# Reordering of the software-pipelined projection stage: layer-norm front, root and back, the transposes, and the q/k projections across PE, ScalarE and VectorE

A Trainium2 kernel in raw Bass, reviewed for correctness before it was run.

## The reference

~~~python
import numpy as np
import jax
import jax.numpy as jnp
def _softmax(x, axis=-1):
    return jax.nn.softmax(x, axis=axis)
def _gelu(x):
    return jax.nn.gelu(x, approximate=True)
def _silu(x):
    return jax.nn.silu(x)
def _sigmoid(x):
    return jax.nn.sigmoid(x)
def _layernorm(x, axis=-1, eps=1e-05):
    m = jnp.mean(x, axis=axis, keepdims=True)
    v = jnp.var(x, axis=axis, keepdims=True)
    return (x - m) / jnp.sqrt(v + eps)
def _scatter_add(tgt, idx, src, axis=0):
    return tgt.at[idx].add(src)
def _segment_sum(src, seg, n):
    return jax.ops.segment_sum(src, seg, n)
kernel_name = 'mk_seq_preln_d1_jaxref_r4_96f8ed'
def setup_inputs(seed: int=0):
    np.random.seed(seed)
    _w = jnp.asarray
    def _L0_attn_setup():
        import jax, jax.numpy as jnp
        import numpy as np
        B, T, D = (2, 512, 256)
        H = 16
        HD = D // H
        WINDOW = 128
        N_GLOBAL = 1
        SCALE = 1.0 / np.sqrt(HD)
        def _attend_mask(T):
            idx = jnp.arange(T)
            dist = jnp.abs(idx[:, None] - idx[None, :])
            attend = dist <= WINDOW
            glb = idx < N_GLOBAL
            attend = attend | glb[:, None] | glb[None, :]
            return attend
        key = jax.random.key(seed)
        ks = jax.random.split(key, 5)
        scale_w = 1.0 / np.sqrt(D)
        return {'x': jax.random.normal(ks[0], (B, T, D), dtype=jnp.float32), 'Wq': jax.random.normal(ks[1], (D, D), dtype=jnp.float32) * scale_w, 'Wk': jax.random.normal(ks[2], (D, D), dtype=jnp.float32) * scale_w, 'Wv': jax.random.normal(ks[3], (D, D), dtype=jnp.float32) * scale_w, 'Wo': jax.random.normal(ks[4], (D, D), dtype=jnp.float32) * scale_w}
    _L0_attn_in = _L0_attn_setup()
    def _L0_ffn_setup():
        import jax, jax.numpy as jnp
        import numpy as np
        def _bitlinear(x, w_latent):
            scale = jax.lax.stop_gradient(jnp.clip(jnp.mean(jnp.abs(w_latent), axis=1, keepdims=True), 1e-05, None))
            tern = jnp.clip(jnp.round(w_latent / scale), -1.0, 1.0)
            w = w_latent + jax.lax.stop_gradient(tern - w_latent)
            return x @ (w * scale).T
        key = jax.random.key(seed)
        ks = jax.random.split(key, 6)
        dim, hidden, rank = (256, 1024, 16)
        B, S = (4, 1024)
        x = jax.random.normal(ks[0], (B, S, dim), dtype=jnp.float32)
        w_fc = 0.02 * jax.random.normal(ks[1], (hidden, dim), dtype=jnp.float32)
        w_proj = 0.02 * jax.random.normal(ks[2], (dim, hidden), dtype=jnp.float32)
        u = 0.02 * jax.random.normal(ks[3], (hidden, rank), dtype=jnp.float32)
        v = 0.02 * jax.random.normal(ks[4], (rank, dim), dtype=jnp.float32)
        fast_b = jax.random.normal(ks[5], (rank, rank), dtype=jnp.float32)
        gate = jnp.float32(0.05)
        return {'x': x, 'fast_b': fast_b, 'w_fc': w_fc, 'w_proj': w_proj, 'u': u, 'v': v, 'gate': gate}
    _L0_ffn_in = _L0_ffn_setup()
    _d = {'L0_attn_x': _L0_attn_in['x'], 'L0_attn_Wq': _L0_attn_in['Wq'], 'L0_attn_Wk': _L0_attn_in['Wk'], 'L0_attn_Wv': _L0_attn_in['Wv'], 'L0_attn_Wo': _L0_attn_in['Wo'], 'L0_ffn_fast_b': _L0_ffn_in['fast_b'], 'L0_ffn_w_fc': _L0_ffn_in['w_fc'], 'L0_ffn_w_proj': _L0_ffn_in['w_proj'], 'L0_ffn_u': _L0_ffn_in['u'], 'L0_ffn_v': _L0_ffn_in['v'], 'L0_ffn_gate': _L0_ffn_in['gate']}
    _x0 = _d['L0_attn_x']
    _d['L0_attn_x'] = jax.random.normal(jax.random.fold_in(jax.random.key(seed), 1), (4, 2048, 256), dtype=_x0.dtype)
    del _x0
    return _d
def reference(L0_attn_x, L0_attn_Wq, L0_attn_Wk, L0_attn_Wv, L0_attn_Wo, L0_ffn_fast_b, L0_ffn_w_fc, L0_ffn_w_proj, L0_ffn_u, L0_ffn_v, L0_ffn_gate):
    def _L0_attn_ref(x, Wq, Wk, Wv, Wo):
        import jax, jax.numpy as jnp
        import numpy as np
        B, T, D = (2, 512, 256)
        H = 16
        HD = D // H
        WINDOW = 128
        N_GLOBAL = 1
        SCALE = 1.0 / np.sqrt(HD)
        def _attend_mask(T):
            idx = jnp.arange(T)
            dist = jnp.abs(idx[:, None] - idx[None, :])
            attend = dist <= WINDOW
            glb = idx < N_GLOBAL
            attend = attend | glb[:, None] | glb[None, :]
            return attend
        Bb, Tt, Dd = x.shape
        q = (x @ Wq.T).reshape(Bb, Tt, H, HD).transpose(0, 2, 1, 3)
        k = (x @ Wk.T).reshape(Bb, Tt, H, HD).transpose(0, 2, 1, 3)
        v = (x @ Wv.T).reshape(Bb, Tt, H, HD).transpose(0, 2, 1, 3)
        attend = _attend_mask(Tt)
        logits = jnp.einsum('bhqd,bhkd->bhqk', q, k) * SCALE
        logits = jnp.where(attend[None, None, :, :], logits, -jnp.inf)
        weights = jax.nn.softmax(logits, axis=-1)
        weights = jnp.nan_to_num(weights)
        out = jnp.einsum('bhqk,bhkd->bhqd', weights, v)
        out = out.transpose(0, 2, 1, 3).reshape(Bb, Tt, Dd)
        return out @ Wo.T
    def _L0_ffn_ref(x, fast_b, w_fc, w_proj, u, v, gate):
        import jax, jax.numpy as jnp
        import numpy as np
        def _bitlinear(x, w_latent):
            scale = jax.lax.stop_gradient(jnp.clip(jnp.mean(jnp.abs(w_latent), axis=1, keepdims=True), 1e-05, None))
            tern = jnp.clip(jnp.round(w_latent / scale), -1.0, 1.0)
            w = w_latent + jax.lax.stop_gradient(tern - w_latent)
            return x @ (w * scale).T
        h = _bitlinear(x, w_fc) + gate * (x @ v.T @ fast_b.T @ u.T)
        r = jnp.maximum(h, 0.0)
        return _bitlinear(r * r, w_proj)
    x = L0_attn_x
    x = x + _L0_attn_ref(_layernorm(x, axis=-1), L0_attn_Wq, L0_attn_Wk, L0_attn_Wv, L0_attn_Wo)
    x = x + _L0_ffn_ref(_layernorm(x, axis=-1), L0_ffn_fast_b, L0_ffn_w_fc, L0_ffn_w_proj, L0_ffn_u, L0_ffn_v, L0_ffn_gate)
    return x
_drawn_inputs = setup_inputs
def setup_inputs(seed=0):
    import zlib
    import numpy as np
    out = dict(_drawn_inputs(seed))
    spreads = {}
    factors = {'L0_ffn_fast_b': 8.0, 'L0_ffn_u': 8.0, 'L0_ffn_v': 8.0}
    for name, (base, spread) in spreads.items():
        noise = np.random.default_rng([zlib.crc32(name.encode()), seed]).standard_normal(out[name].shape)
        drawn = base * np.exp(spread * noise) if base else spread * noise
        out[name] = jnp.asarray(drawn.astype(out[name].dtype))
    for name, factor in factors.items():
        out[name] = (out[name] * factor).astype(out[name].dtype)
    return out
~~~

## The kernel before

This version passed the check below.

Parts that the change does not touch are left out, as marked.

~~~python
from contextlib import ExitStack
import numpy as np
import concourse.bass as bass
from concourse import mybir
ACT = mybir.ActivationFunctionType
ALU = mybir.AluOpType
AX = mybir.AxisListType
F32 = mybir.dt.float32
F32R = mybir.dt.float32r
BF16 = mybir.dt.bfloat16
P = 128
B, T, D = 4, 2048, 256
H, HD = 16, 16
HID = 1024
RANK = 16
N = B * T
KT = D // P
GT = 512
TB = GT // P
G = N // GT
GB = T // GT
VW = HD + 1
VROW = H * VW
EPS = 1e-5
QSCALE = 1.0 / float(np.sqrt(HD))
NEG = -3.0e38
ROUND = 4
DMA = 16
HIGH, MID, LOW = 0, 1, 2
K_SLOTS = (HIGH, MID, LOW, HIGH, MID, HIGH)
Q_SLOTS = (HIGH, HIGH, HIGH, MID, MID, LOW)
SLOT_ROWS = len(K_SLOTS) * HD
SHIFT_ROWS = 3
NQ = 4
UPG = H // NQ
UNITS = G * UPG
UPB = GB * UPG
WIN = GT + 2 * P
class Group:
    def __init__(self, i, k):
        self.g = i * ROUND + k
        self.par, self.half = k % 2, i * (ROUND // 2) + k // 2
        self.ring, self.turn = k % 4, i * (ROUND // 4) + k // 4
def wait(eng, sem, value):
    if isinstance(value, int) and value <= 0:
        return
    eng.wait_ge(sem, value)
class Turn:
# ... lines 49 to 53 left out
    def wait(self, value):
        self.looped = self.looped or not isinstance(value, int)
        if self.looped and isinstance(value, int):
            self.eng.wait_ge(self.sem, value)
        else:
# ... lines 59 to 76 left out
class Norm:
    STEPS = 9
    def __init__(self, nc, ctx, name):
        def sb(n, shape):
            return ctx.enter_context(nc.sbuf_tensor(f"{name}_{n}", shape, F32))
# ... lines 82 to 89 left out
        self.s_step = ctx.enter_context(nc.semaphore(f"{name}_step"))
        self.s_sd = ctx.enter_context(nc.semaphore(f"{name}_sd"))
        self.s_back = ctx.enter_context(nc.semaphore(f"{name}_back"))
    def begin(self, v):
        self.stats_turn = Turn(v, self.s_step, f"{self.name}_stats_turn", 1, 3)
    def front(self, v, x, q):
        par, base = q.par, q.g * 3
        for t in range(TB):
# ... lines 98 to 105 left out
    def root(self, a, q):
        a.wait_ge(self.s_step, q.g * 3 + 3)
        a.activation(self.sd[:, q.par, :], self.ve[:, q.par, :], ACT.Sqrt).then_inc(self.s_sd, 1)
    def back(self, v, x, xn, q):
        par, base = q.par, q.g * 6
        v.wait_ge(self.s_sd, q.g + 1)
        v.reciprocal(self.r0[:], self.sd[:, par, :]).then_inc(self.s_back, 1)
        v.wait_ge(self.s_back, base + 1)
        v.tensor_tensor(self.t0[:], self.ve[:, par, :], self.r0[:], ALU.mult).then_inc(self.s_back, 1)
        v.wait_ge(self.s_back, base + 2)
        v.tensor_tensor(self.t0[:], self.t0[:], self.r0[:], ALU.mult).then_inc(self.s_back, 1)
        v.wait_ge(self.s_back, base + 3)
        v.tensor_scalar(self.t0[:], self.t0[:], -0.5, 1.5, ALU.mult, ALU.add).then_inc(self.s_back, 1)
        v.wait_ge(self.s_back, base + 4)
        v.tensor_tensor(self.rs[:], self.t0[:], self.r0[:], ALU.mult).then_inc(self.s_back, 1)
        v.wait_ge(self.s_back, base + 5)
        for t in range(TB):
            ins = v.tensor_scalar(xn[:, t, :], x[:, t, :], self.mv[:, par, t, 0:1], self.rs[:, t:t + 1],
                                  ALU.subtract, ALU.mult)
        ins.then_inc(self.s_back, 1)
    def done(self, q):
        return q.g * 6 + 6
def three_pass(pe, out, lhs_hi, lhs_lo, rhs_hi, rhs_lo):
# ... lines 129 to 134 left out
def stage_project(nc, x, weights, qk_dram, kf_dram, va_dram):
    with ExitStack() as ctx:
        def sb(name, shape, dt=F32):
            return ctx.enter_context(nc.sbuf_tensor(f"p_{name}", shape, dt))
        def sem(name):
            return ctx.enter_context(nc.semaphore(f"p_{name}"))
        ident = sb("ident", [P, P])
        w_in = sb("w_in", [P, 3, KT, D])
        wt_hi = sb("wt_hi", [P, 3, KT, D], F32R)
        wt_lo = sb("wt_lo", [P, 3, KT, D], F32R)
        xb = sb("x", [P, 4, TB, D])
        xn = sb("xn", [P, 2, TB, D])
        xt_hi = sb("xt_hi", [P, 2, KT, GT], F32R)
        xt_lo = sb("xt_lo", [P, 2, KT, GT], F32R)
        parts = sb("parts", [P, 2, 2 * KT, 3, GT], BF16)
        rest = sb("rest", [P, 2 * KT, GT])
        kf = sb("kf", [P, 2, KT, GT])
        va = sb("va", [P, 2, TB, H, VW])
        banks = [ctx.enter_context(nc.psum_tensor(f"p_bank{i}", [P, GT], F32)) for i in range(8)]
        t_bank, qk_bank, v_bank = banks[0:2], banks[2:6], banks[6:8]
        norm = Norm(nc, ctx, "n1")
        s_w, s_id, s_ones = sem("weights_in"), sem("ident"), sem("ones")
        s_wt, s_whi, s_wlo = sem("w_turned"), sem("w_hi"), sem("w_lo")
        s_x = [sem(f"x_in{i}") for i in range(4)]
        s_t, s_hi, s_lo = sem("turned"), sem("xt_hi"), sem("xt_lo")
        s_qk, s_v = sem("qk"), sem("v")
        s_kf, s_high, s_rest, s_mid, s_low, s_vout = (
            sem("kf"), sem("high"), sem("rest"), sem("mid"), sem("low"), sem("v_out"))
        s_out = [sem("out0"), sem("out1")]
        STORES = 8
        x_v = x.rearrange("b (g t p) d -> (b g) p t d", t=TB, p=P)
        LN, LT, LP = 1, 2, 3
        block = ctx.enter_context(nc.Block())
        @block.sync
        def _(sp):
            for w in range(3):
                sp.dma_start(w_in[:, w], weights[w].rearrange("(m p) k -> p m k", p=P)).then_inc(s_w, DMA)
            def body(at):
                if q := at(0):
                    wait(sp, norm.s_back, (q.g - 4) * 6 + 6)
                    sp.dma_start(xb[:, q.ring], x_v[bass.ds(q.g, 1)].rearrange("a p t d -> (a p) t d")
                                 ).then_inc(s_x[q.ring], DMA)
                if q := at(LP):
                    sp.wait_ge(s_kf, q.g * 2 + 2)
                    sp.wait_ge(s_low, q.g * 4 + 4)
                    cols = bass.ds(q.g * GT, GT)
                    for s in range(2):
                        for part in range(3):
                            sp.dma_start(qk_dram[s, part, :, cols].rearrange("(m p) t -> p m t", p=P),
                                         parts[:, q.par, KT * s:KT * s + KT, part, :]).then_inc(s_out[q.par], DMA)
                    sp.dma_start(kf_dram[:, cols].rearrange("(m p) t -> p m t", p=P),
                                 kf[:, q.par]).then_inc(s_out[q.par], DMA)
                    sp.wait_ge(s_vout, q.g * 2 + 2)
                    sp.dma_start(va_dram[cols, :].rearrange("(t p) n -> p t n", p=P),
                                 va[:, q.par].rearrange("p t h e -> p t (h e)")).then_inc(s_out[q.par], DMA)
            sweep(sp, body, LP)
            for par in range(2):
                sp.wait_ge(s_out[par], DMA * STORES * (G // 2))
        @block.gpsimd
        def _(pool):
            pool.memset(va[:, :, :, :, HD:VW], 1.0).then_inc(s_ones, 1)
            identity(pool, ident[:], s_id)
            def body(at):
                if q := at(LP):
                    for u in range(2 * KT):
                        pool.wait_ge(s_mid, q.g * 4 + u + 1)
                        pool.tensor_tensor(parts[:, q.par, u, LOW, :], rest[:, u, :],
                                           parts[:, q.par, u, MID, :], ALU.subtract).then_inc(s_low, 1)
            sweep(pool, body, LP)
        @block.tensor
        def _(pe):
            pe.wait_ge(s_id, 2)
            for w in range(3):
                pe.wait_ge(s_w, 3 * DMA)
                for k in range(KT):
                    for m in range(KT):
                        ins = pe.transpose(banks[w][:, k * D + m * P:k * D + m * P + P],
                                           w_in[:, w, m, k * P:k * P + P], ident[:])
                ins.then_inc(s_wt, 1)
            pe.wait_ge(s_wlo, 3)
            def body(at):
                if q := at(LT):
                    pe.wait_ge(norm.s_back, norm.done(q))
                    for k in range(KT):
                        wait(pe, s_lo, (q.g - 1) * KT + k + 1)
                        for t in range(TB):
                            ins = pe.transpose(t_bank[k][:, t * P:t * P + P],
                                               xn[:, q.par, t, k * P:k * P + P], ident[:])
                        ins.then_inc(s_t, 1)
                if q := at(LP):
                    pe.wait_ge(s_lo, q.g * KT + KT)
                    xh = [xt_hi[:, q.par, k, :] for k in range(KT)]
                    xl = [xt_lo[:, q.par, k, :] for k in range(KT)]
                    for u in range(2 * KT):
                        w, m = u // KT, (u % KT) * P
                        wait(pe, s_rest, (q.g - 1) * 4 + u + 1)
                        three_pass(pe, qk_bank[u][:], [wt_hi[:, w, k, m:m + P] for k in range(KT)],
                                   [wt_lo[:, w, k, m:m + P] for k in range(KT)], xh, xl).then_inc(s_qk, 1)
                    for c in range(2):
                        wait(pe, s_vout, (q.g - 1) * 2 + c + 1)
                        for t in range(2):
                            cut = slice((2 * c + t) * P, (2 * c + t + 1) * P)
                            ins = three_pass(pe, v_bank[c][:, t * D:t * D + D], [a[:, cut] for a in xh],
                                             [a[:, cut] for a in xl], [wt_hi[:, 2, k, :] for k in range(KT)],
                                             [wt_lo[:, 2, k, :] for k in range(KT)])
                        ins.then_inc(s_v, 1)
            sweep(pe, body, LP)
        @block.scalar
        def _(act):
            for w in range(3):
                act.wait_ge(s_wt, w + 1)
                act.activation(wt_hi[:, w].rearrange("p k n -> p (k n)"), banks[w][:], ACT.Copy).then_inc(s_whi, 1)
            def mid(q, u):
                act.wait_ge(s_rest, q.g * 4 + u + 1)
                act.activation(parts[:, q.par, u, MID, :], rest[:, u, :], ACT.Copy).then_inc(s_mid, 1)
            def body(at):
                if q := at(LN):
                    norm.root(act, q)
                if q := at(LT):
                    wait(act, s_v, (q.g - 2) * 2 + 2)
                    for k in range(KT):
                        act.wait_ge(s_t, q.g * KT + k + 1)
                        act.activation(xt_hi[:, q.par, k, :], t_bank[k][:], ACT.Copy).then_inc(s_hi, 1)
                if q := at(LP):
                    wait(act, s_out[q.par], q.half * DMA * STORES)
                    for u in range(2 * KT):
                        act.wait_ge(s_qk, q.g * 4 + u + 1)
                        if u >= KT:
                            act.activation(kf[:, q.par, u - KT, :], qk_bank[u][:], ACT.Copy).then_inc(s_kf, 1)
                        act.activation(parts[:, q.par, u, HIGH, :], qk_bank[u][:], ACT.Copy,
                                       scale=QSCALE if u < KT else 1.0).then_inc(s_high, 1)
                        if u:
                            mid(q, u - 1)
                    mid(q, 2 * KT - 1)
                    if isinstance(q.g, int) and q.g == 0:
                        act.wait_ge(s_ones, 1)
                    for c in range(2):
                        act.wait_ge(s_v, q.g * 2 + c + 1)
                        for t in range(2):
                            ins = act.activation(va[:, q.par, 2 * c + t, :, 0:HD],
                                                 v_bank[c][:, t * D:t * D + D].rearrange("p (h e) -> p h e", h=H),
                                                 ACT.Copy)
                        ins.then_inc(s_vout, 1)
            sweep(act, body, LP)
        @block.vector
        def _(dve):
            norm.begin(dve)
            for w in range(3):
                dve.wait_ge(s_whi, w + 1)
                dve.tensor_tensor(wt_lo[:, w].rearrange("p k n -> p (k n)"), banks[w][:],
                                  wt_hi[:, w].bitcast(F32).rearrange("p k n -> p (k n)"),
                                  ALU.subtract).then_inc(s_wlo, 1)
            def body(at):
                if q := at(LN):
                    dve.wait_ge(s_x[q.ring], (q.turn + 1) * DMA)
                    norm.front(dve, xb[:, q.ring], q)
                if q := at(LT):
                    for k in range(KT):
                        dve.wait_ge(s_hi, q.g * KT + k + 1)
                        dve.tensor_tensor(xt_lo[:, q.par, k, :], t_bank[k][:], xt_hi[:, q.par, k, :].bitcast(F32),
                                          ALU.subtract).then_inc(s_lo, 1)
                if q := at(LP):
                    for u in range(2 * KT):
                        dve.wait_ge(s_high, q.g * 4 + u + 1)
                        wait(dve, s_low, (q.g - 1) * 4 + u + 1)
                        dve.scalar_tensor_tensor(out=rest[:, u, :], in0=qk_bank[u][:],
                                                 scalar=QSCALE if u < KT else 1.0,
                                                 in1=parts[:, q.par, u, HIGH, :],
                                                 op0=ALU.mult, op1=ALU.subtract).then_inc(s_rest, 1)
                if q := at(LN):
                    wait(dve, s_t, (q.g - 2) * KT + KT)
                    norm.back(dve, xb[:, q.ring], xn[:, q.par], q)
            sweep(dve, body, LP)
class Unit:
    def __init__(self, b, i):
        self.i, self.gi, self.hq = i, i // UPG, i % UPG
        self.n = b * UPB + i
        self.g = b * GB + self.gi
        self.batch = b
        self.gpar = self.gi % 2
        self.ghalf = b * (GB // 2) + self.gi // 2
        self.upar = i % 2
        self.uhalf = b * (UPB // 2) + i // 2
def march(eng, body, lags):
    def step(b, i):
        def at(lag):
            j = i - lag
            if j >= 0:
                return Unit(b, j) if not isinstance(b, int) or b < B else None
            if isinstance(b, int) and b == 0:
                return None
            return Unit(b - 1, j + UPB)
        return at
    for i in range(UPB):
        body(step(0, i))
    with eng.Fori(1, B) as b:
        for i in range(UPB):
            body(step(b, i))
    for i in range(lags):
        body(step(B, i))
SCORE_TILES = ((0, 0, 1, 0, 3), (0, 3, -1, 0, 1),
               (1, 0, 0, 0, 2), (1, 2, 3, 2, 2),
               (2, 0, 4, 3, 1), (2, 1, 2, 1, 3))
HEAD_COLS = 3 * GT
CUT_LOW = ((0, 1), (6, 1), (8, 2))
CUT_HIGH = ((2, 2), (5, 1), (11, 1))
SUM_ORDER = (1, 2, 0, 3, -1, 4)
CHUNK = 2 * GT
CHUNKS = NQ * HEAD_COLS // CHUNK
TILES = NQ * TB
TURN_OF_TILE = tuple(j + 1 if j < 2 else j + 2 for j in range(TILES))
TURN_OF_M, TURN_OF_S = 0, 3
L_KEY0, L_MAX, L_SHIFT, L_SCORE, L_SUM, L_OUT = 2, 3, 4, 5, 6, 7
def in_group(gi, kb):
    return not (gi == 0 and kb == -1) and not (gi == GB - 1 and kb == TB)
def stage_attend(nc, qk_dram, va_dram, o_dram):
    with ExitStack() as ctx:
        def sb(name, shape, dt=F32):
            return ctx.enter_context(nc.sbuf_tensor(f"a_{name}", shape, dt))
        def sem(name):
            return ctx.enter_context(nc.semaphore(f"a_{name}"))
# ... lines 356 to 360 left out
        k0 = sb("k0", [P, H], BF16)
        ident = sb("ident", [P, P])
        band = sb("band", [P, 3 * P + 1], BF16)
        gate0 = sb("gate0", [P, NQ, TB])
# ... lines 365 to 377 left out
        score = [ctx.enter_context(nc.psum_tensor(f"a_score{i}", [P, CHUNK], F32)) for i in range(2)]
        sum_bank = [ctx.enter_context(nc.psum_tensor(f"a_sum{i}", [P, GT], F32)) for i in range(2)]
        turn = [ctx.enter_context(nc.psum_tensor(f"a_turn{i}", [P, GT], F32)) for i in range(2)]
        s_init, s_pool = sem("init"), sem("pool_init")
        s_load = [[sem(f"qk_in{g}{q}") for q in range(UPG)] for g in range(2)]
        s_v, s_v0 = [sem("v_in0"), sem("v_in1")], sem("v0_in")
        s_row = [sem("row0"), sem("row1")]
        s_k0 = sem("k0")
# ... lines 386 to 395 left out
        LOADS = 2 * len(K_SLOTS)
# ... lines 397 to 400 left out
        def _(sp):
            def body(at):
                if u := at(0):
# ... lines 404 to 408 left out
                    for s in range(len(K_SLOTS)):
# ... lines 410 to 413 left out
                        sp.dma_start(qw[u.gpar][u.hq][r, :, :],
                                     qk_dram[0, Q_SLOTS[s], h0 * HD:(h0 + NQ) * HD, queries]
                                     .rearrange("(h d) t -> d h t", d=HD)).then_inc(s_load[u.gpar][u.hq], DMA)
                if (u := at(L_MAX)) and u.hq == 0:
                    wait(sp, s_sum, (u.n - UPG * 2) + UPG)
                    lo, hi = window(u.gi)
                    sp.dma_start(vw[:, u.gpar, lo:hi, :],
                                 va_dram[bass.ds(u.g * GT + (lo - 1) * P, (hi - lo) * P), :]
                                 .rearrange("(w p) n -> p w n", p=P)).then_inc(s_v[u.gpar], DMA)
                if (u := at(L_SCORE)) and u.i == 0:
                    wait(sp, s_t0, u.n)
                    sp.dma_start(v0[:], va_dram[bass.ds(u.batch * T, 1), :].to_broadcast((P, VROW))
                                 ).then_inc(s_v0, DMA)
                if u := at(L_SHIFT):
                    sp.wait_ge(s_shift, u.n * 4 + 4)
                    for part in range(SHIFT_ROWS):
                        row = qw[u.gpar][u.hq][SLOT_ROWS + part:SLOT_ROWS + part + 1, :, :]
                        sp.dma_start(row.rearrange("s h (t q) -> s (h t) q", q=P),
                                     shift[:, u.upar, part, :]).then_inc(s_row[u.upar], DMA)
                if (u := at(L_OUT)) and u.hq == UPG - 1:
                    sp.wait_ge(s_o, u.n + 1)
                    sp.dma_start(o_dram[bass.ds(u.g * GT, GT), :].rearrange("(t p) d -> p t d", p=P),
# ... lines 436 to 440 left out
        def _(pool):
            identity(pool, ident[:], s_pool)
            pool.memset(band[:], 0.0).then_inc(s_pool, 1)
            pool.wait_ge(s_pool, 3)
# ... lines 445 to 484 left out
        def _(pe):
            pe.wait_ge(s_init, 5)
            pe.wait_ge(s_pool, 2)
            def body(at):
                um, ux, us, up, uo = at(L_SHIFT), at(L_MAX), at(L_SCORE), at(L_SUM), at(L_OUT)
                def bank_read(turn_no):
# ... lines 491 to 493 left out
                    elif turn_no == TURN_OF_M + 2:
                        if um:
                            pe.wait_ge(s_m_read, um.n + 1)
                    elif turn_no == TURN_OF_S + 2 and uo:
                        pe.wait_ge(s_s_read, uo.n + 1)
                    elif ux:
# ... lines 500 to 505 left out
                def maxima_turned():
                    if um:
                        pe.wait_ge(s_d0, um.n + 1)
                        bank_read(TURN_OF_M)
                        pe.transpose(turn[TURN_OF_M % 2][:, 0:P], mx[:, um.hq, :], ident[:]).then_inc(s_m, 1)
                def sums_turned():
                    if uo:
                        pe.wait_ge(s_sumout, uo.n + 1)
                        bank_read(TURN_OF_S)
                        for t in range(TB):
                            ins = pe.transpose(turn[TURN_OF_S % 2][:, t * P:t * P + P],
                                               sums[:, uo.upar, t * P:t * P + P], ident[:])
                        ins.then_inc(s_s, 1)
                def max_tile(j):
# ... lines 520 to 527 left out
                    bank_read(k)
                    lo = P if ux.gi == 0 and t == 0 else 0
                    hi = 2 * P if ux.gi == GB - 1 and t == TB - 1 else 3 * P
                    q, kk = qw[ux.gpar][ux.hq], kw[ux.gpar][ux.hq]
                    lhs = q[0:SLOT_ROWS, h, t * P:t * P + P]
                    pe.matmul(turn[k % 2][:, lo:hi], lhs, kk[0:SLOT_ROWS, h, t * P + lo:t * P + hi],
                              start=True, stop=True)
                    key = ux.hq * NQ + h
                    pe.matmul(turn[k % 2][:, hi:hi + 1], lhs, k0[0:SLOT_ROWS, key:key + 1],
                              start=True, stop=True).then_inc(s_tile, 1)
                def score_bank(n):
# ... lines 539 to 546 left out
                    q, kk = qw[us.gpar][us.hq], kw[us.gpar][us.hq]
                    tiles = [x for x in SCORE_TILES if x[0] == third and in_group(us.gi, x[2])]
                    for _, col, kb, qb, m in tiles:
                        ins = pe.matmul(
# ... lines 551 to 555 left out
                def sum_block(o):
# ... lines 557 to 559 left out
                    if o == 0:
                        pe.wait_ge(s_cut, up.n + 1)
                        wait(pe, s_sumout, up.n - 1)
                        if up.hq == 0:
                            pe.wait_ge(s_v[up.gpar], (up.ghalf + 1) * DMA)
                    last = [x for x in SUM_ORDER if in_group(up.gi, x)][-1]
                    if in_group(up.gi, kb):
# ... lines 567 to 593 left out
        def _(act):
            def body(at):
                if u := at(L_OUT):
                    act.wait_ge(s_sum, u.n + 1)
                    wait(act, s_s, u.n - 1)
                    act.activation(sums[:, u.upar, :], sum_bank[u.upar][:], ACT.Copy).then_inc(s_sumout, 1)
                us, ud = at(L_SCORE), at(L_SHIFT)
                for c in range(CHUNKS):
                    if us:
# ... lines 603 to 605 left out
                        act.activation(pe_w[:, us.upar, c * CHUNK:(c + 1) * CHUNK], score[c % 2][:], ACT.Exp
                                       ).then_inc(s_exp, 1)
                    if ud and c == 0:
                        act.wait_ge(s_d0, ud.n + 1)
                        wait(act, s_num, ud.n - 3)
# ... lines 611 to 614 left out
        def _(dve):
# ... lines 616 to 626 left out
            def body(at):
                um, ux, uo = at(L_SHIFT), at(L_MAX), at(L_OUT)
                if (u := at(L_KEY0)) and u.gi == 0:
                    wait(dve, s_tile_read, (u.n - UPG) * TILES + TILES)
                    dve.wait_ge(s_load[0][u.hq], (u.ghalf + 1) * LOADS * DMA)
                    dve.tensor_copy(k0[0:SLOT_ROWS, u.hq * NQ:u.hq * NQ + NQ],
                                    kw[0][u.hq][0:SLOT_ROWS, :, P]).then_inc(s_k0, 1)
                if um:
                    t_in = turn[TURN_OF_M % 2][0:TILES, 0:P]
                    high, mid, low = (shift[:, um.upar, part, :] for part in (HIGH, MID, LOW))
                    dve.wait_ge(s_m, um.n + 1)
                    wait(dve, s_row[um.upar], um.uhalf * DMA * SHIFT_ROWS)
                    dve.tensor_scalar(high, t_in, -1.0, None, ALU.mult).then_inc(s_shift, 1)
                    dve.wait_ge(s_shift, um.n * 4 + 1)
                    dve.scalar_tensor_tensor(out=neg[:, 0, :], in0=t_in, scalar=-1.0, in1=high,
                                             op0=ALU.mult, op1=ALU.subtract).then_inc(s_m_read, 1)
                    dve.wait_ge(s_m_read, um.n + 1)
                    dve.tensor_copy(mid, neg[:, 0, :]).then_inc(s_shift, 1)
                    dve.wait_ge(s_shift, um.n * 4 + 2)
                    dve.tensor_tensor(neg[:, 1, :], neg[:, 0, :], mid, ALU.subtract).then_inc(s_shift, 1)
                    dve.wait_ge(s_shift, um.n * 4 + 3)
                    dve.tensor_copy(low, neg[:, 1, :]).then_inc(s_shift, 1)
                for j in range(TILES):
                    if ux:
                        bank = turn[TURN_OF_TILE[j] % 2]
                        h, t = j // TB, j % TB
                        lo = P if ux.gi == 0 and t == 0 else 0
# ... lines 654 to 687 left out
def stage_row_zero(nc, qk_dram, kf_dram, va_dram, o_dram):
    CH = T // GT
    NB = T // P
    QR = 32
    RUN = 32
    with ExitStack() as ctx:
        def sb(name, shape, dt=F32):
            return ctx.enter_context(nc.sbuf_tensor(f"z_{name}", shape, dt))
        def sem(name):
            return ctx.enter_context(nc.semaphore(f"z_{name}"))
# ... lines 698 to 714 left out
        scores = ctx.enter_context(nc.psum_tensor("z_scores", [P, T], F32))
        turned = ctx.enter_context(nc.psum_tensor("z_turned", [P, 2, GT], F32))
        sums = ctx.enter_context(nc.psum_tensor("z_sums", [P, GT], F32))
        total = ctx.enter_context(nc.psum_tensor("z_total", [P, GT], F32))
# ... lines 719 to 724 left out
        def _(sp):
# ... lines 726 to 732 left out
            for b in range(B):
                sp.dma_start(va[:, b], va_dram[b * T:(b + 1) * T, :].rearrange("(n p) e -> p n e", p=P)
                             ).then_inc(s_v, DMA)
            sp.wait_ge(s_row, 1)
            sp.dma_start(o_dram[0:N:T, :], row[:].rearrange("b h e -> b (h e)")).then_inc(s_out, DMA)
            sp.wait_ge(s_out, DMA)
        @block.gpsimd
        def _(pool):
# ... lines 741 to 746 left out
            for b in range(B):
                pool.affine_select(out=own[:], in_=own[:], compare_op=ALU.not_equal, fill=1.0, base=-QR * b,
                                   pattern=[[-1, H], [0, VW]], channel_multiplier=1).then_inc(s_pool, 1)
                pool.wait_ge(s_pool, count[1] + 2 + b)
            pool.memset(ident[:], 1.0).then_inc(s_pool, 1)
            pool.wait_ge(s_pool, count[1] + 6)
            pool.affine_select(out=ident[:], in_=ident[:], compare_op=ALU.is_equal, fill=0.0, base=0,
                               pattern=[[-1, P]], channel_multiplier=1).then_inc(s_pool, 1)
            assert count[1] + 7 == 3 * (KT + 1) + 7
        POOL_DONE = 3 * (KT + 1) + 7
# ... lines 757 to 790 left out
        def _(pe):
# ... lines 792 to 800 left out
            for n in range(NB // TB):
# ... lines 802 to 805 left out
                ins.then_inc(s_turn, 1)
            pe.wait_ge(s_v, B * DMA)
            pe.wait_ge(s_wt, NB // TB)
            for n in range(NB):
# ... lines 810 to 816 left out
def stage_feed(nc, x, o_dram, wo, fast_b, w_fc, w_proj, u, v, gate, out):
    MH = HID // P
    with ExitStack() as ctx:
        def sb(name, shape, dt=F32):
            return ctx.enter_context(nc.sbuf_tensor(f"f_{name}", shape, dt))
        def sem(name):
            return ctx.enter_context(nc.semaphore(f"f_{name}"))
# ... lines 824 to 849 left out
        banks = [ctx.enter_context(nc.psum_tensor(f"f_bank{i}", [P, GT], F32)) for i in range(8)]
# ... lines 851 to 864 left out
        WEIGHTS = 7
        block = ctx.enter_context(nc.Block())
        LA, LX, LF, LB = 1, 2, 3, 4
        @block.sync
        def _(sp):
# ... lines 870 to 879 left out
            def body(at):
                if q := at(LB):
                    sp.wait_ge(s_fin, q.g * KT + KT)
                    sp.dma_start(out_v[bass.ds(q.g, 1)].rearrange("a p t d -> (a p) t d"), xb[:, q.ring]
                                 ).then_inc(s_out[q.ring], DMA)
                if q := at(0):
                    wait(sp, s_ot, (q.g - 2) * KT + KT)
                    sp.dma_start(ob[:, q.par], o_dram[bass.ds(q.g * GT, GT), :]
                                 .rearrange("(t p) d -> p t d", p=P)).then_inc(s_o[q.par], DMA)
                    wait(sp, s_out[q.ring], q.turn * DMA)
                    sp.dma_start(xb[:, q.ring], x_v[bass.ds(q.g, 1)].rearrange("a p t d -> (a p) t d")
                                 ).then_inc(s_x[q.ring], DMA)
            sweep(sp, body, LB)
            for i in range(4):
# ... lines 894 to 907 left out
        def _(pe):
# ... lines 909 to 914 left out
            ins.then_inc(s_pt, 1)
            pe.transpose(banks[1][:, 0:P], u_in[:].rearrange("p m r -> p (m r)"), ident[:]).then_inc(s_pt, 1)
            pe.wait_ge(s_prep, 1)
            pe.matmul(banks[2][:, 0:D], fb_rep[:].rearrange("a m b -> a (m b)"), v_in[:],
# ... lines 919 to 944 left out
            def body(at):
                qa, qx, qf, qb = at(LA), at(LX), at(LF), at(LB)
                def back():
                    if not qb:
                        return
                    pe.wait_ge(s_yc, qb.g * KT + KT)
                    for c in range(2):
                        if qf:
                            pe.wait_ge(s_lo, qf.g * KT + c + 1)
                        wait(pe, s_fin, qb.g * KT)
                        for t in range(2):
                            for m in range(KT):
                                ins = pe.transpose(t_bank[c][:, t * D + m * P:t * D + m * P + P],
                                                   yt[:, m, (2 * c + t) * P:(2 * c + t + 1) * P], ident[:])
                        ins.then_inc(s_back, 1)
                def turn_o():
                    if not qa:
                        return
                    pe.wait_ge(s_o[qa.par], (qa.half + 1) * DMA)
                    for k in range(KT):
                        if qb:
                            pe.wait_ge(s_fin, qb.g * KT + k + 1)
                        else:
                            wait(pe, s_lo, (qa.g - 2) * KT + k + 1)
                            wait(pe, s_otc, (qa.g - 1) * KT + k + 1)
                        for t in range(TB):
# ... lines 971 to 973 left out
                def turn_norm():
                    if not qx:
                        return
                    pe.wait_ge(norm.s_back, norm.done(qx))
                    for k in range(KT):
                        if qa:
# ... lines 980 to 997 left out
                def hidden(j):
                    if not qf:
                        return
                    if j == 0:
                        pe.wait_ge(s_lo, qf.g * KT + KT)
                    wait(pe, s_r, qf.g * MH + j - 1)
                    three_pass(pe, h_bank[j % 2][:], [w1_hi[:, k, j * P:j * P + P] for k in range(KT)],
                               [w1_lo[:, k, j * P:j * P + P] for k in range(KT)],
                               [xt_hi[:, qf.par, k, :] for k in range(KT)],
                               [xt_lo[:, qf.par, k, :] for k in range(KT)]).then_inc(s_h, 1)
                def output(j):
                    if not qf:
# ... lines 1010 to 1031 left out
        def _(act):
            act.wait_ge(s_pt, 1)
            act.activation(wo_t[:].rearrange("p k n -> p (k n)"), banks[0][:], ACT.Copy).then_inc(s_pc, 1)
            act.wait_ge(s_pt, 2)
            act.activation(u_t[:], banks[1][:, 0:P], ACT.Copy).then_inc(s_pc, 1)
            act.wait_ge(s_pc, 2)
            for m in range(MH):
                act.activation(u_m[:, m, :], u_t[:], ACT.Copy, scale=tile_of[:, m:m + 1]).then_inc(s_pc, 1)
            for n in range(4):
                act.wait_ge(s_pt, 2 + n + 1)
                k, c = n // 2, n % 2 * GT
                act.activation(w1_hi[:, k, c:c + GT], banks[n % 2][:], ACT.Copy).then_inc(s_w1hi, 1)
            for n in range(4):
                act.wait_ge(s_pt, 6 + n + 1)
# ... lines 1046 to 1052 left out
            def body(at):
                qa, qx, qf, qb = at(LA), at(LX), at(LF), at(LB)
                for j in range(MH):
# ... lines 1056 to 1059 left out
                    if j == 1 and qa:
                        for k in range(KT):
                            act.wait_ge(s_ot, qa.g * KT + k + 1)
                            wait(act, s_a, (qa.g - 1) * 2 + 2)
                            act.activation(ot[:, k, :], t_bank[k][:], ACT.Copy).then_inc(s_otc, 1)
                    if j == 3 and qx:
                        norm.root(act, qx)
                if qx:
                    for k in range(KT):
                        act.wait_ge(s_xt, qx.g * KT + k + 1)
                        wait(act, s_h, (qx.g - 2) * MH + MH)
                        act.activation(xt_hi[:, qx.par, k, :], t_bank[k][:], ACT.Copy).then_inc(s_hi, 1)
                if qf:
                    act.wait_ge(s_y, qf.g * MH + MH)
                    wait(act, s_back, (qf.g - 1) * KT + KT)
                    for m in range(KT):
                        act.activation(yt[:, m, :], y_bank[m][:], ACT.Copy, scale=mag2[:, m:m + 1]).then_inc(s_yc, 1)
            sweep(act, body, LB)
        @block.vector
        def _(dve):
# ... lines 1080 to 1110 left out
            for n in range(4):
                k, c = n // 2, n % 2 * GT
                dve.wait_ge(s_w1hi, n + 1)
                dve.tensor_tensor(w1_lo[:, k, c:c + GT], banks[n % 2][:], w1_hi[:, k, c:c + GT].bitcast(F32),
                                  ALU.subtract).then_inc(s_pc, 1)
            def low_of_squares(q, j):
                dve.wait_ge(s_r2hi, q.g * MH + j + 1)
# ... lines 1118 to 1120 left out
            def body(at):
                qa, qx, qf, qb = at(LA), at(LX), at(LF), at(LB)
                if qb:
                    for c in range(2):
                        dve.wait_ge(s_back, qb.g * KT + c + 1)
                        rows = xb[:, qb.ring, 2 * c:2 * c + 2, :].rearrange("p t d -> p (t d)")
                        dve.tensor_tensor(rows, t_bank[c][:], rows, ALU.add).then_inc(s_fin, 1)
                for j in range(MH):
                    if qf:
# ... lines 1130 to 1136 left out
                    if j == MH - 3 and qx:
                        for k in range(KT):
                            dve.wait_ge(s_hi, qx.g * KT + k + 1)
                            dve.tensor_tensor(xt_lo[:, qx.par, k, :], t_bank[k][:],
                                              xt_hi[:, qx.par, k, :].bitcast(F32), ALU.subtract).then_inc(s_lo, 1)
                if qa:
                    dve.wait_ge(s_x[qa.ring], (qa.turn + 1) * DMA)
                    for c in range(2):
                        dve.wait_ge(s_a, qa.g * 2 + c + 1)
# ... lines 1146 to 1148 left out
def layer(nc, x, wq, wk, wv, wo, fast_b, w_fc, w_proj, u, v, gate, out):
    qk_dram = nc.dram_tensor("qk_parts", [2, 3, D, N], BF16, kind="Internal").ap()
    kf_dram = nc.dram_tensor("k_whole", [D, N], F32, kind="Internal").ap()
    va_dram = nc.dram_tensor("v_ones", [N, VROW], F32, kind="Internal").ap()
    o_dram = nc.dram_tensor("attention", [N, D], F32, kind="Internal").ap()
# ... lines 1154 to 1157 left out
_INS = ["x", "Wq", "Wk", "Wv", "Wo", "fast_b", "w_fc", "w_proj", "u", "v", "gate"]
def kernel(**inputs):
# ... lines 1160 to 1163 left out
    for name in _INS:
# ... lines 1165 to 1169 left out
        args.append(nc.dram_tensor(f"in_{name}", a.shape, mybir.dt.from_np(a.dtype), kind="ExternalInput").ap())
    out = nc.dram_tensor("out", (B, T, D), F32, kind="ExternalOutput").ap()
# ... lines 1172 to 1175 left out
~~~

## The change

The change reschedules `stage_project` so that each trip's transposes and their high/low split fall between the second and third q/k projection units instead of ahead of all of them. The PE can then run projections while VectorE finishes the norm, and ScalarE and VectorE split the transposed tile while later projections stream. The norm is rotated to match: `back` and `root` move to the `LT` slot at the head of the trip, and `front` moves to the tail of the `LN` trip. Arithmetic, buffers and semaphore counts are meant to stay the same.

~~~diff
--- before.py
+++ after.py
@@ -212,25 +212,31 @@
                                            w_in[:, w, m, k * P:k * P + P], ident[:])
                 ins.then_inc(s_wt, 1)
             pe.wait_ge(s_wlo, 3)
             def body(at):
-                if q := at(LT):
-                    pe.wait_ge(norm.s_back, norm.done(q))
-                    for k in range(KT):
-                        wait(pe, s_lo, (q.g - 1) * KT + k + 1)
-                        for t in range(TB):
-                            ins = pe.transpose(t_bank[k][:, t * P:t * P + P],
-                                               xn[:, q.par, t, k * P:k * P + P], ident[:])
-                        ins.then_inc(s_t, 1)
-                if q := at(LP):
+                def turn():
+                    if q := at(LT):
+                        pe.wait_ge(norm.s_back, norm.done(q))
+                        for k in range(KT):
+                            wait(pe, s_lo, (q.g - 1) * KT + k + 1)
+                            for t in range(TB):
+                                ins = pe.transpose(t_bank[k][:, t * P:t * P + P],
+                                                   xn[:, q.par, t, k * P:k * P + P], ident[:])
+                            ins.then_inc(s_t, 1)
+                q = at(LP)
+                if q:
                     pe.wait_ge(s_lo, q.g * KT + KT)
                     xh = [xt_hi[:, q.par, k, :] for k in range(KT)]
                     xl = [xt_lo[:, q.par, k, :] for k in range(KT)]
-                    for u in range(2 * KT):
+                for u in range(2 * KT):
+                    if u == KT:
+                        turn()
+                    if q:
                         w, m = u // KT, (u % KT) * P
                         wait(pe, s_rest, (q.g - 1) * 4 + u + 1)
                         three_pass(pe, qk_bank[u][:], [wt_hi[:, w, k, m:m + P] for k in range(KT)],
                                    [wt_lo[:, w, k, m:m + P] for k in range(KT)], xh, xl).then_inc(s_qk, 1)
+                if q:
                     for c in range(2):
                         wait(pe, s_vout, (q.g - 1) * 2 + c + 1)
                         for t in range(2):
                             cut = slice((2 * c + t) * P, (2 * c + t + 1) * P)
@@ -247,25 +253,28 @@
             def mid(q, u):
                 act.wait_ge(s_rest, q.g * 4 + u + 1)
                 act.activation(parts[:, q.par, u, MID, :], rest[:, u, :], ACT.Copy).then_inc(s_mid, 1)
             def body(at):
-                if q := at(LN):
+                if q := at(LT):
                     norm.root(act, q)
-                if q := at(LT):
-                    wait(act, s_v, (q.g - 2) * 2 + 2)
-                    for k in range(KT):
-                        act.wait_ge(s_t, q.g * KT + k + 1)
-                        act.activation(xt_hi[:, q.par, k, :], t_bank[k][:], ACT.Copy).then_inc(s_hi, 1)
-                if q := at(LP):
+                q = at(LP)
+                if q:
                     wait(act, s_out[q.par], q.half * DMA * STORES)
-                    for u in range(2 * KT):
+                for u in range(2 * KT):
+                    if q:
                         act.wait_ge(s_qk, q.g * 4 + u + 1)
                         if u >= KT:
                             act.activation(kf[:, q.par, u - KT, :], qk_bank[u][:], ACT.Copy).then_inc(s_kf, 1)
                         act.activation(parts[:, q.par, u, HIGH, :], qk_bank[u][:], ACT.Copy,
                                        scale=QSCALE if u < KT else 1.0).then_inc(s_high, 1)
-                        if u:
-                            mid(q, u - 1)
+                    if u == KT - 1 and (t := at(LT)):
+                        wait(act, s_v, (t.g - 2) * 2 + 2)
+                        for k in range(KT):
+                            act.wait_ge(s_t, t.g * KT + k + 1)
+                            act.activation(xt_hi[:, t.par, k, :], t_bank[k][:], ACT.Copy).then_inc(s_hi, 1)
+                    if q and u:
+                        mid(q, u - 1)
+                if q:
                     mid(q, 2 * KT - 1)
                     if isinstance(q.g, int) and q.g == 0:
                         act.wait_ge(s_ones, 1)
                     for c in range(2):
@@ -284,27 +293,28 @@
                 dve.tensor_tensor(wt_lo[:, w].rearrange("p k n -> p (k n)"), banks[w][:],
                                   wt_hi[:, w].bitcast(F32).rearrange("p k n -> p (k n)"),
                                   ALU.subtract).then_inc(s_wlo, 1)
             def body(at):
-                if q := at(LN):
-                    dve.wait_ge(s_x[q.ring], (q.turn + 1) * DMA)
-                    norm.front(dve, xb[:, q.ring], q)
                 if q := at(LT):
-                    for k in range(KT):
-                        dve.wait_ge(s_hi, q.g * KT + k + 1)
-                        dve.tensor_tensor(xt_lo[:, q.par, k, :], t_bank[k][:], xt_hi[:, q.par, k, :].bitcast(F32),
-                                          ALU.subtract).then_inc(s_lo, 1)
-                if q := at(LP):
-                    for u in range(2 * KT):
+                    wait(dve, s_t, (q.g - 2) * KT + KT)
+                    norm.back(dve, xb[:, q.ring], xn[:, q.par], q)
+                q = at(LP)
+                for u in range(2 * KT):
+                    if q:
                         dve.wait_ge(s_high, q.g * 4 + u + 1)
                         wait(dve, s_low, (q.g - 1) * 4 + u + 1)
                         dve.scalar_tensor_tensor(out=rest[:, u, :], in0=qk_bank[u][:],
                                                  scalar=QSCALE if u < KT else 1.0,
                                                  in1=parts[:, q.par, u, HIGH, :],
                                                  op0=ALU.mult, op1=ALU.subtract).then_inc(s_rest, 1)
+                    if u == KT - 1 and (t := at(LT)):
+                        for k in range(KT):
+                            dve.wait_ge(s_hi, t.g * KT + k + 1)
+                            dve.tensor_tensor(xt_lo[:, t.par, k, :], t_bank[k][:],
+                                              xt_hi[:, t.par, k, :].bitcast(F32), ALU.subtract).then_inc(s_lo, 1)
                 if q := at(LN):
-                    wait(dve, s_t, (q.g - 2) * KT + KT)
-                    norm.back(dve, xb[:, q.ring], xn[:, q.par], q)
+                    dve.wait_ge(s_x[q.ring], (q.turn + 1) * DMA)
+                    norm.front(dve, xb[:, q.ring], q)
             sweep(dve, body, LP)
 class Unit:
     def __init__(self, b, i):
         self.i, self.gi, self.hq = i, i // UPG, i % UPG
~~~

## The check

The check is the build for the chip, then a run in the instruction-level simulator with its race detector on. The run must end, and the outputs must be finite and agree with the reference within bounds. The ways it can end:

A. it passes
B. a data race: two accesses to the same memory (SBUF, PSUM or DRAM) that nothing orders, a PSUM bank conflict among them
C. a semaphore race: a wait that different increments can meet, or an increment or clear that is not ordered with a wait and can change what the wait sees
D. deadlock or hang: instructions wait on each other for ever, whether the build finds the cycle, the simulator stops, or the run times out
E. NaN or inf turns up in an output or on the way
F. wrong values: finite, but they differ from the reference by more than the check allows
G. a read of memory that was never written or still holds another tile's data, or an access out of bounds
H. the build refuses the kernel: no space, an operand or instruction that the hardware rules do not allow, or a check of the builder such as low-precision accumulation
I. the chip stops the program with an error

## The review, before the run

Call the trip s. With `LN, LT, LP = 1, 2, 3`, the trip handles groups s-1, s-2 and s-3. KT is 2 and G is 16, so trips run from 0 to 18.

**Norm rotation (most changed).** VectorE used to run front(s-1), low split, rest, back(s-1). It now runs back(s-2), rest and low split, front(s-1). The sequence front(g), back(g), front(g+1), back(g+1) is therefore unchanged on VectorE.
- `back` opens with `v.wait_ge(self.s_sd, q.g + 1)`. `root` waits for `q.g * 3 + 3`, so all of front(g) has finished before `mv` and `ve` are read.
- `sd[:, par]` is rewritten by root(g+2), which needs front(g+2). That comes after back(g), whose reciprocal is already awaited through `s_back`.
- `mv[:, par]` is rewritten by front(g+2). back(g+1) lies between, and its `base + 1` wait covers the last reads of back(g).
- `stats_turn` is still used once per group in group order. The last use is front(15) in trip 16, in the tail.

**xb.** The load of group s waits for `(q.g - 4) * 6 + 6`, which is back(s-4), now in trip s-2. front(s-1) needs the load from SP trip s-1. SP reaches that load after the stores of group s-5, which need only trip s-2 work.

**xn.** back(s-2) waits for `(q.g - 2) * KT + KT` on `s_t`, the transposes of s-4. The PE did those in trip s-2. The PE reads xn after `norm.done(q)`.

**t_bank.** PE writes after `wait(pe, s_lo, (q.g - 1) * KT + k + 1)`. `s_lo` implies VectorE's read has finished, and through `s_hi` ScalarE's read too. ScalarE and VectorE read one bank one after the other. The new neighbours of the transposes write banks 2 to 5, so no accumulation group in a bank is interrupted.

**xt_hi / xt_lo.** ScalarE writes parity s-2 after `wait(act, s_v, (t.g - 2) * 2 + 2)`, the end of the s-4 projections in PE trip s-1. The PE is concurrently reading s-3, the other parity. VectorE's write to `xt_lo` inherits the order through `s_hi`.

**Deadlock, one steady trip.**
- PE u0 and u1 need `s_lo` of s-3 and `s_rest` of s-4, both from VectorE trip s-1.
- `turn()` needs back(s-2), first on VectorE, which needs root(s-2), first on ScalarE, which needs front(s-2) at the end of VectorE trip s-1.
- ScalarE then does high u0, high u1, xt_hi and mid(0). xt_hi needs `turn()`, which follows u1 on the PE.
- VectorE does rest u0, rest u1, then xt_lo. Those rests need high u0 and u1, and `s_low` of s-4. mid(0), now after xt_hi, gates only the pool's work for this group, which VectorE awaits a trip later.
- PE u2 and u3 need rest of s-4. V needs `s_vout` of s-4.

Every edge points to an earlier trip or an earlier place in the same trip, so there is no cycle.

**Fill and drain.** In trip 2, `q = at(LP)` is None, yet the `u` loop still reaches `turn()` and the splits for group 0. The waits at -2, -1 and 0 are skipped by `wait`. In trip 17, `LT` is group 15. In trip 18, `LT` is None and `LP` is 15. All 16 groups pass through each part once, giving 32 `s_t`, 32 `s_lo`, 64 `s_qk` and 96 `s_back` increments as before.

**Python scope.** The walrus `q` inside `turn` is local to it and does not disturb the outer `q`. ScalarE's `t` group is used before `for t in range(2)` reuses the name.

**parts, rest, kf, va, qk_bank, v_bank.** Their waits are unchanged. `wait(act, s_out[q.par], ...)` still precedes the first write. `s_rest` still implies the ScalarE reads of a qk bank are done. No semaphore gains a second incrementing engine.

**Numerics.** Operands and matmul order within each bank are the same, so values should match the earlier version.

The least trusted place is the triple of `turn()`, ScalarE's xt_hi and VectorE's xt_lo in mid-trip, because a wrong interleave there would hang. The edges above close it. Unseen lines in `front`, `Turn` and `sweep` leave a small remainder.

Chances: A 92%, B 2%, C 1%, D 2%, E 0.5%, F 1%, G 0.5%, H 0.8%, I 0.2%.

Forecast: A

## The result

The version passed the check.

## An earlier try

An earlier version of this change failed with a data race:

~~~text
PsumBankConflict: PSUM bank conflict (core 0): DVE READ(p_bank4) and the earlier Activation READ(p_bank4) both use PSUM bank 4, partitions 0-31, and nothing orders them: the earlier instruction is Activation instruction #14 and engine DVE is only synchronized with Activation instructions through #13. Two engines may not access one 2048-byte PSUM bank within the same 32-partition quadrant at the same time, reads included and whether or not their bytes overlap (here partitions 0-127 on Activation and 0-127 on DVE): the bank is one single-ported RAM per partition and the hardware does not arbitrate. On trn2 the NEFF runs to completion and NRT reports TRAINIUM_NC_ERROR_TYPE_PSUM_COLLISION (NRT_EXEC_COMPLETED_WITH_ERR, code 1004), a colliding read can return corrupted data and a colliding Activation or DVE write is mostly dropped; measured for every pairing of a PE write, an Activation read or write and a DVE read or write in one block, clean across quadrants and across banks. Order the two with a semaphore wait, or put them on different banks. (neuron-cc's scheduler fences such pairs, in a pass concourse does not run; Tile serializes the accesses to each PSUM bank.)
[cut]
~~~

From that version to this one:

~~~diff
--- before.py
+++ after.py
@@ -256,22 +256,22 @@
             def body(at):
                 if q := at(LT):
                     norm.root(act, q)
                 q = at(LP)
                 if q:
                     wait(act, s_out[q.par], q.half * DMA * STORES)
                 for u in range(2 * KT):
                     if q:
                         act.wait_ge(s_qk, q.g * 4 + u + 1)
+                        if u >= KT:
+                            act.activation(kf[:, q.par, u - KT, :], qk_bank[u][:], ACT.Copy).then_inc(s_kf, 1)
                         act.activation(parts[:, q.par, u, HIGH, :], qk_bank[u][:], ACT.Copy,
                                        scale=QSCALE if u < KT else 1.0).then_inc(s_high, 1)
-                        if u >= KT:
-                            act.activation(kf[:, q.par, u - KT, :], qk_bank[u][:], ACT.Copy).then_inc(s_kf, 1)
                     if u == KT - 1 and (t := at(LT)):
                         wait(act, s_v, (t.g - 2) * 2 + 2)
                         for k in range(KT):
                             act.wait_ge(s_t, t.g * KT + k + 1)
                             act.activation(xt_hi[:, t.par, k, :], t_bank[k][:], ACT.Copy).then_inc(s_hi, 1)
                     if q and u:
                         mid(q, u - 1)
                 if q:
                     mid(q, 2 * KT - 1)
~~~

## Which parts matter

Each of these was run through the same check:

- the change without its part at lines 251 to 260 (from `if q := at(LN):`) of the kernel before: deadlocked ("DeadlockException: Deadlock detected! / simulate(): machine quiescent with 51 timeline(s) still parked — deadlock: /   core 0 I-1144: parked on SemWait { wait: SyncWait { sync_type: semaphore, id: 100, ant_name: Some("n1_step"), wait_mode: sem_ge_imm, wait_value: Some(6), wait_reg: None }, receive_overhead_ns: 8 }")
- the change without its part at lines 288 to 306 (from `if q := at(LN):`) of the kernel before: passed the check

## Why

Call the trip s. It handles groups s-1 (`LN`), s-2 (`LT`) and s-3 (`LP`).

**Two readers of one qk bank.** For u ≥ KT, ScalarE reads `qk_bank[u]` twice, for `kf` and for the HIGH part. VectorE then reads it for `rest` after `dve.wait_ge(s_high, q.g * 4 + u + 1)`. In this version the `kf` copy stands first and the HIGH copy carries `.then_inc(s_high, 1)`, so that wait covers both reads.

The earlier try swapped the two lines and changed nothing else on the path shown. Its increment then fired with one read still to come, and the check reported DVE and Activation reads of `p_bank4` unordered. `p_bank4` is `qk_bank[2]`, the first unit with `u >= KT`.

The instruction number fits. Count activations from one, leave out waits, and take the first trips in order:
- three weight copies (1 to 3);
- root(0) and two `xt_hi` copies in trip 2 (4 to 6);
- in trip 3, root(1), HIGH 0, HIGH 1, two `xt_hi` copies and mid(0) (7 to 12);
- HIGH 2 is then 13 and `kf` is 14.

The tool says DVE is synchronized "through #13" and names #14.

The same order keeps the PE safe. It rewrites the bank after `s_rest`, which follows `s_high`, which follows both ScalarE reads.

**Where root stands.** VectorE now runs back(s-2), then `xt_lo` of s-2, then front(s-1). ScalarE runs root(s-2) at the head of the trip, then `xt_hi` of s-2. root(s-2) needs front(s-2), at the tail of VectorE's previous trip, so the edge points backwards.

Without the ScalarE part at lines 251 to 260 the run deadlocked. In code order, ScalarE's trip 2 is root(1), then `xt_hi` of group 0. VectorE's trip 2 is back(0), `xt_lo` of group 0, then front(1).

root(1) waits for `q.g * 3 + 3` = 6 on `s_step`, and front(1) supplies those increments. front(1) stands behind `xt_lo`, whose wait `dve.wait_ge(s_hi, t.g * KT + k + 1)` needs `xt_hi`, and `xt_hi` stands behind root(1). The message shows `n1_step` parked at 6. It does not name the engine, but value and order agree. ScalarE's code for `LP` is not live before trip 3, so it plays no part.

**Transposed tile.** The PE writes `t_bank[k]` after `wait(pe, s_lo, (q.g - 1) * KT + k + 1)`. ScalarE reads it after `s_t`, and VectorE reads it after `s_hi`. The two readers are serial, and `s_lo` closes both reads. ScalarE rewrites `xt_hi` only after `wait(act, s_v, (t.g - 2) * 2 + 2)`, when the PE has finished that parity.

The exact VectorE slot is not what holds this together. Without the whole VectorE part (lines 288 to 306) the version passed. There `xt_lo` comes before the rests and back(s-1) closes the trip, waiting for the root that opens ScalarE's next trip.

**Fill.** In trip 2 `at(LP)` is None, yet `turn()` and both splits stand outside `if q:`, so group 0 is still transposed. Nesting them under `if q:` would leave `s_lo` short for group 0 and hang trip 3; not run.

**Not settled.** Reverting the PE part alone was not run, nor was another slot for `turn()`. Whether the new order is faster is not shown.

## On a chip

No run on a chip is shown. The PSUM page of the Trainium skill says that ScalarE and VectorE reads of one bank and quadrant collide on trn2, and that ScalarE's queue is strict FIFO; the safety of the qk banks there rests on that order and on `s_high` firing at the HIGH copy's completion. Timing and speed on the chip are left open, and nothing shown settles them.

## The review in hindsight

The forecast was right. The deciding step was the deadlock trace, above all the edge from `root(s-2)` to "front(s-2) at the end of VectorE trip s-1". The run without the ScalarE part deadlocks when that edge is lost.

There is one gap in the argument, though its conclusion was right. The qk banks were closed with "Their waits are unchanged", followed by "`s_rest` still implies the ScalarE reads of a qk bank are done". The first statement alone does not settle it; the order of the two copies, also unchanged from the version that passed, is needed as well. In the earlier try the waits on these banks were the same, and only the order of the `kf` and HIGH copies differed; it failed on exactly this bank. The second statement is true, but only because `kf` stands before the copy that increments `s_high`. The review did not cite that order, and it did not name the ScalarE and VectorE reads of one qk bank as a possible conflict. The two adjacent activations in the listing show it.

The least-trusted place was also only partly well chosen. It included VectorE's `xt_lo` slot, with the reason that a wrong interleave would hang, yet the whole VectorE part could be taken out and the check still passed. Both splits do lie on the cycle of the run that deadlocked, but the sharper spots were root's slot against front's, and the order of the two reads before `s_high`.

## What to carry to other kernels

When one engine reads a PSUM bank several times before handing it to another engine, check that the semaphore increment sits on the last of those reads; equal waits are not enough, and two reads count as a conflict. When pipeline steps move between lags, write out each engine's order for the first live trips with real semaphore values, and when a producer moves, check its waiter on the other engine against the new order. Do this for each engine separately, because one engine's move may be essential while another's is optional.
